# A change to a kernel

A Trainium2 kernel in Tile. Each change is traced through the code before it is run; then its result is given, and at the end why.

## The inputs

From the reference program:

~~~python
kernel_name = 'mk_pixart_resid_d1_seqx_r2_48d257'
~~~

The reference program's inputs, by name, type and shape:

~~~text
x: float32 [8, 512, 512]
ctx_1024: float32 [8, 512, 512]
cond_1024: float32 [8, 512]
L0_xcond_fusion_W: float32 [512, 1024]
L0_xcond_fusion_b: float32 [512]
L0_xcond_ln_gamma: float32 [512]
L0_xcond_ln_beta: float32 [512]
L0_ffn_W_fc: float32 [2048, 512]
L0_ffn_ln_w: float32 [2048]
L0_ffn_ln_b: float32 [2048]
L0_ffn_W_proj: float32 [512, 2048]
~~~

## The kernel

This version passes the check below.

~~~python
from contextlib import ExitStack
import concourse.bass as bass
import concourse.tile as tile
from concourse import mybir
from concourse.bass import ts
from concourse.masks import make_identity
from concourse._compat import with_exitstack
F32 = mybir.dt.float32
F32R = mybir.dt.float32r
AF = mybir.ActivationFunctionType
ALU = mybir.AluOpType
AX = mybir.AxisListType
PSUM = bass.MemoryType.PSUM
P = 128
LN_EPS = 1e-5
Q_EPS = 1e-6
CLAMP_LO = 1e-8
CLAMP_HI = 1.0 - 1e-8
@with_exitstack
def kernel_body(
    ctx: ExitStack,
    tc: tile.TileContext,
    x: bass.AP,
    gru_wT: bass.AP,
    gru_b: bass.AP,
    fus_wT: bass.AP,
    fus_b: bass.AP,
    gamma: bass.AP,
    beta: bass.AP,
    fc_wT: bass.AP,
    ffn_ln_w: bass.AP,
    ffn_ln_b: bass.AP,
    proj_wT: bass.AP,
    out: bass.AP,
):
    nc = tc.nc
    B, S, H = x.shape
    L = gru_wT.shape[0]
    F = fc_wT.shape[1]
    NC_ = H // P
    NT = S // P
    NF = F // P
    NQ = F // 512
    NP_ = NF // NC_
    TOK = 12
    const = ctx.enter_context(tc.tile_pool(name="const", bufs=1))
    small = ctx.enter_context(tc.tile_pool(name="small", bufs=8))
    wpool = ctx.enter_context(tc.tile_pool(name="wts", bufs=1))
    hp = ctx.enter_context(tc.tile_pool(name="h", bufs=6))
    dram = ctx.enter_context(tc.tile_pool(name="x1", bufs=1, space=bass.MemoryType.DRAM))
    rec = ExitStack()
    ctx.push(rec)
    fusp = rec.enter_context(tc.tile_pool(name="fus", bufs=1))
    tokp = rec.enter_context(tc.tile_pool(name="tok", bufs=TOK))
    xsp = rec.enter_context(tc.tile_pool(name="xs", bufs=9))
    stgp = rec.enter_context(tc.tile_pool(name="stg", bufs=4))
    x1 = [[dram.tile([P, H], F32, tag=f"x1_{b}_{t}", name=f"x1_{b}_{t}") for t in range(NT)] for b in range(B)]
    gw = [wpool.tile([P, NC_, H], F32, tag=f"w{l}", name=f"gw{l}") for l in range(L)]
    xs = {}
    def load_x(use, b, t, queue):
        xs[use, b, t] = xsp.tile([P, H], F32, tag="xs", name=f"x{use}_{b}_{t}")
        queue.dma_start(out=xs[use, b, t], in_=x[b, ts(t, P), :])
    def load_gw(l, queue):
        queue.dma_start(out=gw[l], in_=gru_wT[l].rearrange("(c p) h -> p c h", p=P))
    gb = const.tile([P, L, NC_], F32, name="gb")
    gam = const.tile([P, NC_], F32, name="gam")
    bet = const.tile([P, NC_], F32, name="bet")
    fb = const.tile([P, H], F32, name="fb")
    lnw = const.tile([P, NF], F32, name="lnw")
    lnb = const.tile([P, NF], F32, name="lnb")
    warm = const.tile([P, 1], F32, name="warm")
    nc.vector.memset(warm, 0.0)
    for t in range(0, NT, 2):
        load_x("n", 0, t, nc.sync)
        load_x("n", 0, t + 1, nc.scalar)
    load_gw(0, nc.scalar)
    nc.sync.dma_start(out=gb, in_=gru_b)
    for t in range(NT):
        load_x("n", 1, t, nc.sync)
    nc.sync.dma_start(out=gam, in_=gamma)
    nc.sync.dma_start(out=bet, in_=beta)
    fw = fusp.tile([P, 2 * NC_, H], F32, name="fw")
    nc.sync.dma_start(out=fb, in_=fus_b.broadcast_to([P, H]))
    nc.sync.dma_start(out=fw, in_=fus_wT.rearrange("(c p) h -> p c h", p=P))
    for l in range(1, L):
        load_gw(l, nc.sync)
    nc.sync.dma_start(out=lnw, in_=ffn_ln_w)
    nc.sync.dma_start(out=lnb, in_=ffn_ln_b)
    ident = const.tile([P, P], F32, name="ident")
    make_identity(nc, ident)
    ones = const.tile([P, P], F32, name="ones")
    nc.vector.memset(ones, 1.0)
    mhalf = const.tile([P, 1], F32, name="mhalf")
    nc.vector.memset(mhalf, -0.5)
    ngb = const.tile([P, L, NC_], F32, name="ngb")
    def stats(parts, name, rs=None):
        st = small.tile([P, NQ, 6], F32, tag="st", name=f"st_{name}")
        for i, p in enumerate(parts):
            nc.vector.bn_stats(st[:, i, :], p)
        mv = small.tile([P, 2], F32, tag="mv", name=f"mv_{name}")
        nc.vector.bn_aggr(mv, st[:, : len(parts), :].rearrange("p n s -> p (n s)"))
        ve = small.tile([P, 1], F32, tag="ve", name=f"ve_{name}")
        nc.vector.tensor_scalar(ve, mv[:, 1:2], LN_EPS, None, ALU.add)
        if rs is None:
            rs = small.tile([P, 1], F32, tag="rs", name=f"rs_{name}")
        nc.gpsimd.tensor_tensor(rs, ve, mhalf, ALU.pow)
        return mv[:, 0:1], rs
    def normalise(dst, src, mu_rs):
        nc.vector.tensor_scalar(dst, src, mu_rs[0], mu_rs[1], ALU.subtract, ALU.mult)
    def ternary(dst, w, hi_lo):
        nc.vector.tensor_scalar(dst, w, hi_lo[1], None, ALU.is_lt)
        nc.vector.scalar_tensor_tensor(dst, w, hi_lo[0], dst.bitcast(F32), ALU.is_gt, ALU.subtract)
    def fc_part(i):
        return fc_wT[ts(i % NC_, P), ts(i // NC_, 512)]
    def proj_part(i):
        return proj_wT[ts(i, P), :]
    NW = NQ * NC_
    fcq, pwq = [], []
    with rec, tc.manual_schedule():
        zp = rec.enter_context(tc.tile_pool(name="z", bufs=18))
        gp = rec.enter_context(tc.tile_pool(name="gate", bufs=3))
        ps_u = rec.enter_context(tc.tile_pool(name="ps_u", bufs=3, space=PSUM))
        ps_t = rec.enter_context(tc.tile_pool(name="ps_t", bufs=3, space=PSUM))
        ps_f = rec.enter_context(tc.tile_pool(name="ps_f", bufs=2, space=PSUM))
        nc.scalar.activation(warm, warm, AF.Sigmoid)
        now = [0]
        state = {}
        xT = {}
        rsv = {}
        turns, backs = [], []
        held = [0]
        class Tokens(list):
            def append(self, tile_):
                super().append(tile_)
                self.at = now[0] + 1
        def ready(at):
            if isinstance(at, Tokens):
                return len(at) == NT and at.at <= now[0]
            return at <= now[0] and held[0] < TOK
        def shares(cap_t, cap_b):
            mid, last = [], []
            for q, cap in ((turns, cap_t), (backs, cap_b)):
                for _ in range(cap):
                    if not q or not ready(q[0][0]):
                        break
                    take(q, mid, last)
            return mid, last
        left = {}
        def queue(q, key, at, go):
            left[key] = left.get(key, 0) + 1
            q.append((at, key, go))
        def take(q, mid, last):
            _, key, go = q.pop(0)
            left[key] -= 1
            m, e = go()
            if m is not None:
                mid.append(m)
            last.append(e)
        def need(*keys):
            while any(left.get(k) for k in keys):
                slot(None, 2, 2)
        def tokens(source, tok, rs, name):
            def go():
                src = source()
                mu, r = stats([src], name, rs)
                if tok is None:
                    return None, lambda: None
                nmr = small.tile([P, 1], F32, tag="nmr", name=f"nmr_{name}")
                held[0] += 1
                def mid():
                    nc.vector.scalar_tensor_tensor(nmr, mu, -1.0, r, ALU.mult, ALU.mult)
                def last():
                    tile_ = tokp.tile([P, H], F32, tag="tok", name=f"tok_{name}")
                    nc.scalar.activation(tile_, src, AF.Identity, bias=nmr, scale=r)
                    tok.append(tile_)
                return mid, last
            return go
        def turned(zs, t, name):
            def source():
                pt = ps_t.tile([P, H], F32, tag="pt", name=f"pt_{name}")
                for c in range(NC_):
                    nc.tensor.transpose(pt[:, ts(c, P)], zs[c][:, ts(t, P)], ident)
                return pt
            return source
        def back(toks, dst, c, affine, name):
            def go():
                pf = ps_f.tile([P, S], F32, tag="pf", name=f"pf_{name}")
                for t in range(NT):
                    nc.tensor.transpose(pf[:, ts(t, P)], toks[t][:, ts(c, P)], ident)
                if c == NC_ - 1:
                    held[0] -= NT
                def last():
                    if affine:
                        nc.scalar.activation(
                            dst()[:, c, :], pf, AF.Identity,
                            bias=bet[:, c : c + 1], scale=gam[:, c : c + 1],
                        )
                    else:
                        nc.scalar.copy(dst()[:, c, :], pf)
                return None, last
            return go
        def norm(s, zs, tag):
            toks, at = Tokens(), now[0]
            def dst():
                if s not in state:
                    state[s] = hp.tile([P, NC_, S], F32, tag="h", name=f"h_{s[0]}{s[1]}")
                return state[s]
            for t in range(NT):
                queue(turns, s, at + 2, tokens(turned(zs, t, f"{tag}_{t}"), toks, None, f"{tag}_{t}"))
            for c in range(NC_):
                queue(backs, s, toks, back(toks, dst, c, True, f"{tag}_{c}"))
        def norm_last(s, tag):
            rsv[s] = small.tile([P, NT], F32, tag="rsv", name=f"rsv_{tag}")
            zs = [state[s][:, c, :] for c in range(NC_)]
            for t in range(NT):
                queue(turns, s, now[0] + 2, tokens(turned(zs, t, f"{tag}_{t}"), None, rsv[s][:, t : t + 1], f"{tag}_{t}"))
        def norm_x(b, at, gap):
            toks = Tokens()
            def dst():
                if b not in xT:
                    xT[b] = hp.tile([P, NC_, S], F32, tag="h", name=f"xT_{b}")
                return xT[b]
            for t in range(NT):
                queue(xturns, b, at + gap * t, tokens(lambda t=t: xs["n", b, t], toks, None, f"x{b}_{t}"))
            for c in range(NC_):
                queue(xbacks, b, toks, back(toks, dst, c, False, f"x{b}_{c}"))
        xturns, xbacks = [], []
        def x_shares():
            mid, last = [], []
            for q in (xturns, xbacks):
                if q and ready(q[0][0]):
                    take(q, mid, last)
            return mid, last
        pace = [2]
        extra = []
        def slot(work=None, cap_t=1, cap_b=1):
            end = work() if work is not None else None
            mid, last = shares(cap_t, cap_b)
            m, e = x_shares()
            if end is not None:
                end(mid + m)
            else:
                for f in mid + m:
                    f()
            for f in last + e:
                f()
            if extra and now[0] % pace[0] == 0:
                extra.pop(0)()
            now[0] += 1
        def gates(h, l, o, name, scans):
            def work():
                u = ps_u.tile([P, S], F32, tag="u", name=f"u_{name}")
                for c in range(NC_):
                    nc.tensor.matmul(
                        u, lhsT=gw[l][:, c, ts(o, P)], rhs=h[:, c, :],
                        start=(c == 0), stop=(c == NC_ - 1),
                    )
                z = zp.tile([P, S], F32, tag="z", name=f"z_{name}")
                t = gp.tile([P, S], F32, tag="t", name=f"t_{name}")
                a = gp.tile([P, S], F32, tag="a", name=f"a_{name}")
                nc.scalar.activation(a, u, AF.Sigmoid, bias=ngb[:, l, o : o + 1], scale=-1.0)
                nc.scalar.activation(z, u, AF.Sigmoid, bias=gb[:, l, o : o + 1])
                nc.scalar.activation(t, u, AF.Tanh, bias=gb[:, l, o : o + 1])
                def end(mid):
                    nc.vector.tensor_scalar(a, a, CLAMP_HI, CLAMP_LO, ALU.min, ALU.max)
                    nc.vector.tensor_tensor(z, z, t, ALU.mult)
                    for f in mid:
                        f()
                    scans(a, z)
                return end
            return work
        def scan(dst, a, z, backward):
            d = slice(None, None, -1) if backward else slice(None)
            nc.vector.tensor_tensor_scan(dst[:, d], a[:, d], z[:, d], 0.0, ALU.mult, ALU.add)
        def first_layer(b, cap=1):
            need(b)
            zf, zb = [], []
            h = xT[b]
            for o in range(NC_):
                def scans(a, z, o=o):
                    f = zp.tile([P, S], F32, tag="z", name=f"zf_{b}_{o}")
                    scan(f, a, z, False)
                    scan(z, a, z, True)
                    zf.append(f)
                    zb.append(z)
                slot(gates(h, 0, o, f"{b}_0_{o}", scans), cap, cap)
            state[b, 0] = xT.pop(b)
            now[0] -= 1
            norm((b, 0), zf, f"{b}0_0")
            norm((b, 1), zb, f"{b}1_0")
            now[0] += 1
        def layer(s, l, cap=1):
            need(s)
            zs = []
            h = state[s]
            for o in range(NC_):
                def scans(a, z, o=o):
                    scan(z, a, z, s[1] == 1)
                    zs.append(z)
                    if l < L - 1:
                        nc.vector.tensor_tensor(z, z, h[:, o, :], ALU.add)
                    elif o == NC_ - 1:
                        for c in range(NC_):
                            nc.vector.tensor_tensor(h[:, c, :], zs[c], h[:, c, :], ALU.add)
                slot(gates(h, l, o, f"{s[0]}{s[1]}_{l}_{o}", scans), cap, cap)
            now[0] -= 1
            if l < L - 1:
                norm(s, zs, f"{s[0]}{s[1]}_{l}")
            else:
                norm_last(s, f"{s[0]}{s[1]}_{l}")
            now[0] += 1
        def fusion(b):
            need((b, 0), (b, 1))
            hs = [state.pop((b, 0)), state.pop((b, 1))]
            rs = [rsv.pop((b, 0)), rsv.pop((b, 1))]
            for t in range(NT):
                def work(t=t):
                    xt = xs["f", b, t]
                    nc.vector.tensor_tensor(xt, xt, fb, ALU.add)
                    pus = []
                    for d in range(2):
                        pu = ps_u.tile([P, H], F32, tag="u", name=f"pu_{b}_{t}_{d}")
                        for c in range(NC_):
                            nc.tensor.matmul(
                                pu, lhsT=hs[d][:, c, ts(t, P)], rhs=fw[:, d * NC_ + c, :],
                                start=(c == 0), stop=(c == NC_ - 1),
                            )
                        pus.append(pu)
                    def end(mid):
                        for f in mid:
                            f()
                        for d in range(2):
                            nc.vector.scalar_tensor_tensor(
                                xt, pus[d], rs[d][:, t : t + 1], xt, ALU.mult, ALU.add
                            )
                        nc.sync.dma_start(out=x1[b][t], in_=xt)
                    return end
                slot(work, 2, 2)
        sums = {n: const.tile([P, NW], F32, name=f"sums_{n}") for n in ("fc", "pw")}
        limits = {}
        def staged(part, i, name):
            w = stgp.tile([P, 512], F32, tag="stg", name=f"{name}_{i}")
            nc.sync.dma_start(out=w, in_=part(i))
            return w
        def absolute(part, i, name):
            w = staged(part, i, f"{name}a")
            nc.scalar.activation(w, w, AF.Abs, accum_out=sums[name][:, i : i + 1])
        def total(name):
            tot = const.tile([P, 1], F32, name=f"tot_{name}")
            nc.vector.tensor_reduce(tot, sums[name], AX.X, ALU.add)
            return tot
        def threshold(name, tot):
            pth = ps_u.tile([P, 512], F32, tag="u", name=f"pth_{name}")
            nc.tensor.matmul(pth[:, 0:1], lhsT=ones, rhs=tot, start=True, stop=True)
            absmean = const.tile([P, 1], F32, name=f"absmean_{name}")
            nc.vector.tensor_scalar(absmean, pth[:, 0:1], 1.0 / (H * F), Q_EPS, ALU.mult, ALU.add)
            hi = const.tile([P, 1], F32, name=f"hi_{name}")
            nc.vector.tensor_scalar(hi, absmean, 0.5, None, ALU.mult)
            lo = const.tile([P, 1], F32, name=f"lo_{name}")
            nc.vector.tensor_scalar(lo, absmean, -0.5, None, ALU.mult)
            limits[name] = (hi, lo)
        def quantised(made, part, i, name, new):
            if i % NC_ == 0:
                made.append(new(i // NC_))
            w = staged(part, i, f"{name}b")
            ternary(made[-1][:, i % NC_, :], w, limits[name])
        def new_fc(i):
            return wpool.tile([P, NC_, 512], F32R, tag=f"w{i}", name=f"fcq{i}")
        def new_pw(i):
            return hp.tile([P, NP_, 512], F32R, tag="h", name=f"pwq{i}")
        def fold_beta():
            pb = ps_u.tile([P, H], F32, tag="u", name="pb")
            for k in range(2 * NC_):
                c = k % NC_
                nc.tensor.matmul(
                    pb, lhsT=bet[:, c : c + 1].broadcast_to([P, P]), rhs=fw[:, k, :],
                    start=(k == 0), stop=(k == 2 * NC_ - 1),
                )
            def end(mid):
                for f in mid:
                    f()
                nc.vector.tensor_tensor(fb, pb, fb, ALU.add)
                for k in range(2 * NC_):
                    c = k % NC_
                    nc.vector.tensor_scalar(fw[:, k, :], fw[:, k, :], gam[:, c : c + 1], None, ALU.mult)
            return end
        def fold_mean(d):
            pm = ps_u.tile([P, H], F32, tag="u", name=f"pm_{d}")
            for c in range(NC_):
                nc.tensor.matmul(
                    pm, lhsT=ones, rhs=fw[:, d * NC_ + c, :], start=(c == 0), stop=(c == NC_ - 1),
                )
            def end(mid):
                for f in mid:
                    f()
                for c in range(NC_):
                    w = fw[:, d * NC_ + c, :]
                    nc.vector.scalar_tensor_tensor(w, pm, -1.0 / H, w, ALU.mult, ALU.add)
            return end
        def load_pair(use, b):
            for t in range(NT):
                load_x(use, b, t, nc.sync)
        def freed(l):
            for i in range(l * NC_, (l + 1) * NC_):
                extra.append(lambda i=i: quantised(fcq, fc_part, i, "fc", new_fc))
            if l < 2:
                for i in range(l * NC_, (l + 1) * NC_):
                    extra.append(lambda i=i: quantised(pwq, proj_part, i, "pw", new_pw))
        def start_x(b):
            srcs = [xs["n", b, t] for t in range(NT)]
            found = [stats([s], f"x{b}_{t}") for t, s in enumerate(srcs)]
            toks = Tokens()
            for t in range(NT):
                tile_ = tokp.tile([P, H], F32, tag="tok", name=f"tok_x{b}_{t}")
                if t == NT - 1:
                    normalise(tile_, srcs[t], found[t])
                else:
                    nmr = small.tile([P, 1], F32, tag="nmr", name=f"nmr_x{b}_{t}")
                    nc.vector.scalar_tensor_tensor(nmr, found[t][0], -1.0, found[t][1], ALU.mult, ALU.mult)
                    nc.scalar.activation(tile_, srcs[t], AF.Identity, bias=nmr, scale=found[t][1])
                toks.append(tile_)
            held[0] += NT
            xT[b] = hp.tile([P, NC_, S], F32, tag="h", name=f"xT_{b}")
            return [back(toks, lambda: xT[b], c, False, f"x{b}_{c}") for c in range(NC_)]
        for go in start_x(0):
            go()[1]()
        for go in start_x(1):
            queue(xbacks, 1, 0, go)
        nc.vector.tensor_scalar(ngb, gb, -1.0, None, ALU.mult)
        first_layer(0)
        first_layer(1, 2)
        slot(fold_beta, 2, 2)
        for b in range(0, B, 2):
            last_pair = b + 2 == B
            if b == 0:
                for name, part in (("fc", fc_part), ("pw", proj_part)):
                    for i in range(NW):
                        extra.append(lambda n=name, p=part, i=i: absolute(p, i, n))
                    tots = []
                    extra.append(lambda n=name, tots=tots: tots.append(total(n)))
                    extra.append(lambda n=name, tots=tots: threshold(n, tots[0]))
            for l in range(1, L):
                if last_pair:
                    pace[0] = 1
                    freed(l - 1)
                for s in ((b, 0), (b, 1), (b + 1, 0), (b + 1, 1)):
                    if l == L - 1 and not last_pair and s[1] == 0:
                        norm_x(s[0] + 2, now[0], 1)
                    if l == L - 2 and not last_pair and s[1] == 1:
                        load_pair("n", s[0] + 2)
                    layer(s, l, 2 if s[0] == 0 and l == 1 else 1)
                    if s[0] == 1 and l == 1:
                        slot(lambda d=s[1]: fold_mean(d))
            if last_pair:
                freed(L - 1)
            load_pair("f", b)
            if not last_pair:
                first_layer(b + 2)
            load_pair("f", b + 1)
            fusion(b)
            if not last_pair:
                first_layer(b + 3)
            fusion(b + 1)
        while extra:
            extra.pop(0)()
        for i in range(2 * NC_, NW):
            quantised(pwq, proj_part, i, "pw", new_pw)
    xpool = ctx.enter_context(tc.tile_pool(name="xres", bufs=3))
    pwp = ctx.enter_context(tc.tile_pool(name="rows", bufs=1))
    xres = {}
    tokp = ctx.enter_context(tc.tile_pool(name="ytok", bufs=4))
    ypool = ctx.enter_context(tc.tile_pool(name="y", bufs=2))
    gpool = ctx.enter_context(tc.tile_pool(name="g", bufs=2))
    accp = ctx.enter_context(tc.tile_pool(name="acc", bufs=1))
    ps_h = ctx.enter_context(tc.tile_pool(name="ps_h", bufs=2, space=PSUM))
    ps_x = ctx.enter_context(tc.tile_pool(name="ps_x", bufs=2, space=PSUM))
    ps_o = ctx.enter_context(tc.tile_pool(name="ps_o", bufs=1, space=PSUM))
    parts = []
    for v, name in ((lnw, "lnw"), (lnb, "lnb")):
        hi = const.tile([P, NF], F32R, name=f"{name}_hi")
        lo = const.tile([P, NF], F32R, name=f"{name}_lo")
        nc.vector.tensor_copy(hi, v)
        nc.vector.tensor_tensor(lo, v, hi.bitcast(F32), ALU.subtract)
        parts.append((hi, lo))
    def block_in(b):
        xres[b] = xpool.tile([P, NT, H], F32, tag="x1", name=f"xr{b}")
        for t in range(NT):
            nc.sync.dma_start(out=xres[b][:, t, :], in_=x1[b][t])
        srcs = [xres[b][:, t, :] for t in range(NT)]
        found = [stats([s], f"y{b}_{t}") for t, s in enumerate(srcs)]
        toks = []
        for t in range(NT):
            tok = tokp.tile([P, H], F32, tag="tok", name=f"ytok_{b}_{t}")
            normalise(tok, srcs[t], found[t])
            toks.append(tok)
        hi = ypool.tile([P, NC_, S], F32R, tag="yhi", name=f"yhi_{b}")
        lo = ypool.tile([P, NC_, S], F32R, tag="ylo", name=f"ylo_{b}")
        for c in range(NC_):
            px = ps_x.tile([P, S], F32, tag="px", name=f"py_{b}_{c}")
            for t in range(NT):
                nc.tensor.transpose(px[:, ts(t, P)], toks[t][:, ts(c, P)], ident)
            nc.scalar.copy(hi[:, c, :], px)
            nc.vector.tensor_tensor(lo[:, c, :], px, hi.bitcast(F32)[:, c, :], ALU.subtract)
        return hi, lo
    ys = {0: block_in(0), 1: block_in(1)}
    rows = []
    for (hi, lo), name in zip(parts, ("c1", "c2")):
        pc = ps_x.tile([P, H], F32, tag="px", name=f"p_{name}")
        for k in range(NF):
            for i, part in enumerate((hi, lo)):
                nc.tensor.matmul(
                    pc, lhsT=part[:, k : k + 1].broadcast_to([P, P]), rhs=pwq[k // NP_][:, k % NP_, :],
                    start=(k == 0 and i == 0), stop=(k == NF - 1 and i == 1),
                )
        row = pwp.tile([P, H], F32, tag=name, name=name)
        nc.scalar.copy(row, pc)
        rows.append(row)
    c1, c2 = rows
    def ffn(b):
        yhi, ylo = ys.pop(b)
        for t in range(NT):
            xt = xres[b][:, t, :]
            nc.gpsimd.tensor_tensor(xt, xt, c2, ALU.add)
        po = [ps_o.tile([P, H], F32, tag=f"po{t}", name=f"po_{b}_{t}") for t in range(NT)]
        acc = accp.tile([P, S], F32, tag="acc", name=f"acc_{b}")
        acc2 = accp.tile([P, S], F32, tag="acc2", name=f"acc2_{b}")
        def fc(k):
            ph = ps_h.tile([P, S], F32, tag="ph", name=f"ph_{b}_{k}")
            for c in range(NC_):
                w = fcq[k // NP_][:, c, ts(k % NP_, P)]
                nc.tensor.matmul(ph, lhsT=w, rhs=yhi[:, c, :], start=(c == 0), stop=False)
                nc.tensor.matmul(ph, lhsT=w, rhs=ylo[:, c, :], start=False, stop=(c == NC_ - 1))
            g = gpool.tile([P, S], F32, tag="g", name=f"g_{b}_{k}")
            nc.scalar.activation(g, ph, AF.Gelu)
            ghi = gpool.tile([P, S], F32R, tag="ghi", name=f"ghi_{b}_{k}")
            nc.scalar.activation(ghi, g, AF.Copy, scale=lnw[:, k : k + 1])
            sq = gpool.tile([P, S], F32, tag="sq", name=f"sq_{b}_{k}")
            nc.scalar.activation(sq, g, AF.Square)
            glo = gpool.tile([P, S], F32R, tag="glo", name=f"glo_{b}_{k}")
            nc.vector.scalar_tensor_tensor(
                glo, g, lnw[:, k : k + 1], ghi.bitcast(F32), ALU.mult, ALU.subtract
            )
            return g, sq, ghi, glo
        prev = None
        for k in range(NF + 1):
            cur = fc(k) if k < NF else None
            if prev is not None:
                g, sq, ghi, glo = prev
                kp = k - 1
                for t in range(NT):
                    for i, part in enumerate((ghi, glo)):
                        nc.tensor.matmul(
                            po[t], lhsT=part[:, ts(t, P)], rhs=pwq[kp // NP_][:, kp % NP_, :],
                            start=(kp == 0 and i == 0), stop=(kp == NF - 1 and i == 1),
                        )
                if kp == 0:
                    first = (g, sq)
                elif kp == 1:
                    nc.vector.tensor_tensor(acc, first[0], g, ALU.add)
                    nc.vector.tensor_tensor(acc2, first[1], sq, ALU.add)
                else:
                    nc.vector.tensor_tensor(acc, acc, g, ALU.add)
                    nc.vector.tensor_tensor(acc2, acc2, sq, ALU.add)
            prev = cur
        pst = ps_x.tile([P, 512], F32, tag="px", name=f"pst_{b}")
        for t in range(NT):
            for i, v in enumerate((acc, acc2)):
                nc.tensor.matmul(
                    pst[:, 2 * t + i : 2 * t + i + 1], lhsT=v[:, ts(t, P)], rhs=ones[:, 0:1],
                    start=True, stop=True,
                )
        sums = small.tile([P, NT, 2], F32, tag="sums", name=f"sums_{b}")
        nc.vector.tensor_scalar(
            sums, pst[:, 0 : 2 * NT].rearrange("p (t i) -> p t i", i=2), 1.0 / F, None, ALU.mult
        )
        nmu = small.tile([P, NT], F32, tag="nmu", name=f"nmu_{b}")
        nc.vector.tensor_scalar(nmu, sums[:, :, 0], -1.0, None, ALU.mult)
        var = small.tile([P, NT], F32, tag="var", name=f"var_{b}")
        nc.vector.tensor_tensor(var, nmu, sums[:, :, 0], ALU.mult)
        nc.vector.tensor_tensor(var, var, sums[:, :, 1], ALU.add)
        nc.vector.tensor_scalar(var, var, 0.0, LN_EPS, ALU.max, ALU.add)
        rsg = small.tile([P, NT], F32, tag="rsg", name=f"rsg_{b}")
        nc.gpsimd.tensor_tensor(rsg, var, mhalf.broadcast_to([P, NT]), ALU.pow)
        for t in range(NT):
            xt = xres[b][:, t, :]
            cen = gpool.tile([P, H], F32, tag="sq", name=f"cen_{b}_{t}")
            nc.vector.scalar_tensor_tensor(cen, c1, nmu[:, t : t + 1], po[t], ALU.mult, ALU.add)
            nc.vector.scalar_tensor_tensor(xt, cen, rsg[:, t : t + 1], xt, ALU.mult, ALU.add)
            nc.sync.dma_start(out=out[b, ts(t, P), :], in_=xt)
    for b in range(B):
        ffn(b)
        if b + 2 < B:
            ys[b + 2] = block_in(b + 2)
def kernel(**inputs):
    import numpy as _np
    import concourse.bacc as _bacc
    import concourse.tile as _tile
    from concourse.bass_utils import run_bass_kernel_spmd as _run
    L = 4
    def cols(v):
        return v.reshape(-1, P).T
    x = _np.asarray(inputs["x"])
    cond = _np.asarray(inputs["cond_1024"])[:L]
    laid = {
        "x": x,
        "gru_wT": _np.asarray(inputs["ctx_1024"])[:L].transpose(0, 2, 1),
        "gru_b": cond.reshape(L, -1, P).transpose(2, 0, 1),
        "fus_wT": _np.asarray(inputs["L0_xcond_fusion_W"]).T,
        "fus_b": _np.asarray(inputs["L0_xcond_fusion_b"]).reshape(1, -1),
        "gamma": cols(_np.asarray(inputs["L0_xcond_ln_gamma"])),
        "beta": cols(_np.asarray(inputs["L0_xcond_ln_beta"])),
        "fc_wT": _np.asarray(inputs["L0_ffn_W_fc"]).T,
        "ffn_ln_w": cols(_np.asarray(inputs["L0_ffn_ln_w"])),
        "ffn_ln_b": cols(_np.asarray(inputs["L0_ffn_ln_b"])),
        "proj_wT": _np.asarray(inputs["L0_ffn_W_proj"]).T,
    }
    nc = _bacc.Bacc("TRN2", target_bir_lowering=False, num_devices=1)
    arrays, args = {}, []
    for name, a in laid.items():
        a = _np.ascontiguousarray(a)
        arrays[f"in_{name}_dram"] = a
        args.append(
            nc.dram_tensor(f"in_{name}_dram", a.shape, mybir.dt.from_np(a.dtype), kind="ExternalInput").ap()
        )
    args.append(nc.dram_tensor("out_0_dram", x.shape, F32, kind="ExternalOutput").ap())
    with _tile.TileContext(nc) as tc:
        kernel_body(tc, *args)
    r = _run(nc, [arrays], core_ids=[0])
    return r.results[0]["out_0_dram"]
~~~

## The check

Each version is built for the chip and then run in the instruction-level simulator with its race detector on. The run must end, and the outputs must be finite and agree with the reference within bounds. A version can fail by a data race, a semaphore race, a deadlock, NaN or inf, wrong values, a read of memory that it has not written, or a refusal by the build. The simulator fills memory that was never written with NaN and refuses most reads of bytes that still belong to an earlier tile. Tile gives a tile its slot at its first write; tiles of one tag take their slots in the order in which the code first writes them, while other ready work may be reordered; a deadlock over slots is found when the kernel is built. The race detector takes semaphore waits and drains, with what follows from them, as order. Queue order serves between TensorE's matmuls and transposes, except in the row-tile case below; on another engine it does not order a compute instruction's write after an earlier compute instruction's read, whatever the distance. It also counts as data races, when nothing orders them, two engines on one PSUM bank and 32-partition quadrant, reads included; two matmuls from different row tiles of one tiling mode into one bank and quadrant; and two Pool instructions in which different Q7 cores both read or both write the same 16 partitions, the cores being counted from each operand's start partition. A wait on an engine's compute instruction covers its earlier compute instructions. Most reads of SBUF or PSUM bytes last written under another tensor's name are refused, padding included.

## Change 1, to the kernel above

~~~diff
--- before.py
+++ after.py
@@ -48,11 +48,13 @@
     wpool = ctx.enter_context(tc.tile_pool(name="wts", bufs=1))
     hp = ctx.enter_context(tc.tile_pool(name="h", bufs=6))
     dram = ctx.enter_context(tc.tile_pool(name="x1", bufs=1, space=bass.MemoryType.DRAM))
+    tokp = ctx.enter_context(tc.tile_pool(name="tok", bufs=TOK))
+    xsp = ctx.enter_context(tc.tile_pool(name="xs", bufs=9))
+    zp = ctx.enter_context(tc.tile_pool(name="z", bufs=16))
+    ps_f = ctx.enter_context(tc.tile_pool(name="ps_f", bufs=2, space=PSUM))
     rec = ExitStack()
     ctx.push(rec)
     fusp = rec.enter_context(tc.tile_pool(name="fus", bufs=1))
-    tokp = rec.enter_context(tc.tile_pool(name="tok", bufs=TOK))
-    xsp = rec.enter_context(tc.tile_pool(name="xs", bufs=9))
     stgp = rec.enter_context(tc.tile_pool(name="stg", bufs=4))
     x1 = [[dram.tile([P, H], F32, tag=f"x1_{b}_{t}", name=f"x1_{b}_{t}") for t in range(NT)] for b in range(B)]
     gw = [wpool.tile([P, NC_, H], F32, tag=f"w{l}", name=f"gw{l}") for l in range(L)]
@@ -114,14 +116,28 @@
         return fc_wT[ts(i % NC_, P), ts(i // NC_, 512)]
     def proj_part(i):
         return proj_wT[ts(i, P), :]
+    def load_y(b):
+        for t in range(NT):
+            xs["y", b, t] = xsp.tile([P, H], F32, tag="xs", name=f"xy_{b}_{t}")
+            nc.sync.dma_start(out=xs["y", b, t], in_=x1[b][t])
+    ys = {}
+    def y_chunk(b, toks, c, px):
+        for t in range(NT):
+            nc.tensor.transpose(px[:, ts(t, P)], toks[t][:, ts(c, P)], ident)
+        def split():
+            hi = zp.tile([P, S], F32R, tag="z", name=f"yhi_{b}_{c}")
+            lo = zp.tile([P, S], F32R, tag="z", name=f"ylo_{b}_{c}")
+            nc.scalar.copy(hi, px)
+            nc.vector.tensor_tensor(lo, px, hi.bitcast(F32), ALU.subtract)
+            ys.setdefault(b, []).append((hi, lo))
+        return split
     NW = NQ * NC_
     fcq, pwq = [], []
-    with rec, tc.manual_schedule():
-        zp = rec.enter_context(tc.tile_pool(name="z", bufs=18))
+    ctx.enter_context(tc.manual_schedule())
+    with rec:
         gp = rec.enter_context(tc.tile_pool(name="gate", bufs=3))
         ps_u = rec.enter_context(tc.tile_pool(name="ps_u", bufs=3, space=PSUM))
         ps_t = rec.enter_context(tc.tile_pool(name="ps_t", bufs=3, space=PSUM))
-        ps_f = rec.enter_context(tc.tile_pool(name="ps_f", bufs=2, space=PSUM))
         nc.scalar.activation(warm, warm, AF.Sigmoid)
         now = [0]
         state = {}
@@ -224,6 +240,20 @@
                 queue(xturns, b, at + gap * t, tokens(lambda t=t: xs["n", b, t], toks, None, f"x{b}_{t}"))
             for c in range(NC_):
                 queue(xbacks, b, toks, back(toks, dst, c, False, f"x{b}_{c}"))
+        def norm_y(b):
+            toks = Tokens()
+            def turn_back(c):
+                def go():
+                    pf = ps_f.tile([P, S], F32, tag="pf", name=f"py_{b}_{c}")
+                    last = y_chunk(b, toks, c, pf)
+                    if c == NC_ - 1:
+                        held[0] -= NT
+                    return None, last
+                return go
+            for t in range(NT):
+                queue(xturns, ("y", b), 0, tokens(lambda t=t: xs["y", b, t], toks, None, f"y{b}_{t}"))
+            for c in range(NC_):
+                queue(xbacks, ("y", b), toks, turn_back(c))
         xturns, xbacks = [], []
         def x_shares():
             mid, last = [], []
@@ -448,6 +478,10 @@
                         norm_x(s[0] + 2, now[0], 1)
                     if l == L - 2 and not last_pair and s[1] == 1:
                         load_pair("n", s[0] + 2)
+                    if last_pair and s == (b, 1) and l == L - 2:
+                        load_y(0)
+                    if last_pair and s == (b, 0) and l == L - 1:
+                        norm_y(0)
                     layer(s, l, 2 if s[0] == 0 and l == 1 else 1)
                     if s[0] == 1 and l == 1:
                         slot(lambda d=s[1]: fold_mean(d))
@@ -460,137 +494,157 @@
             fusion(b)
             if not last_pair:
                 first_layer(b + 3)
+            if last_pair:
+                for i in range(2 * NC_, 3 * NC_):
+                    extra.append(lambda i=i: quantised(pwq, proj_part, i, "pw", new_pw))
             fusion(b + 1)
         while extra:
             extra.pop(0)()
-        for i in range(2 * NC_, NW):
+        for i in range(3 * NC_, NW):
             quantised(pwq, proj_part, i, "pw", new_pw)
-    xpool = ctx.enter_context(tc.tile_pool(name="xres", bufs=3))
-    pwp = ctx.enter_context(tc.tile_pool(name="rows", bufs=1))
-    xres = {}
-    tokp = ctx.enter_context(tc.tile_pool(name="ytok", bufs=4))
-    ypool = ctx.enter_context(tc.tile_pool(name="y", bufs=2))
-    gpool = ctx.enter_context(tc.tile_pool(name="g", bufs=2))
-    accp = ctx.enter_context(tc.tile_pool(name="acc", bufs=1))
-    ps_h = ctx.enter_context(tc.tile_pool(name="ps_h", bufs=2, space=PSUM))
-    ps_x = ctx.enter_context(tc.tile_pool(name="ps_x", bufs=2, space=PSUM))
-    ps_o = ctx.enter_context(tc.tile_pool(name="ps_o", bufs=1, space=PSUM))
-    parts = []
-    for v, name in ((lnw, "lnw"), (lnb, "lnb")):
-        hi = const.tile([P, NF], F32R, name=f"{name}_hi")
-        lo = const.tile([P, NF], F32R, name=f"{name}_lo")
-        nc.vector.tensor_copy(hi, v)
-        nc.vector.tensor_tensor(lo, v, hi.bitcast(F32), ALU.subtract)
-        parts.append((hi, lo))
-    def block_in(b):
-        xres[b] = xpool.tile([P, NT, H], F32, tag="x1", name=f"xr{b}")
+    gpool = ctx.enter_context(tc.tile_pool(name="g", bufs=3, reuse_waits="tile"))
+    partp = ctx.enter_context(tc.tile_pool(name="parts", bufs=4, reuse_waits="tile"))
+    accp = ctx.enter_context(tc.tile_pool(name="acc", bufs=1, reuse_waits="tile"))
+    ps_x = ctx.enter_context(tc.tile_pool(name="ps_x", bufs=2, space=PSUM, reuse_waits="tile"))
+    ps_o = ctx.enter_context(tc.tile_pool(name="ps_o", bufs=1, space=PSUM, reuse_waits="tile"))
+    LAG = 2
+    comb = hp.tile([P, NF, 4, 32], F32R, tag="h", name="comb")
+    for i, v in enumerate((lnw, lnb)):
+        v = v.unsqueeze(2).broadcast_to([P, NF, 32])
+        nc.vector.tensor_copy(comb[:, :, 2 * i, :], v)
+        nc.vector.tensor_tensor(comb[:, :, 2 * i + 1, :], v, comb[:, :, 2 * i, :].bitcast(F32), ALU.subtract)
+    pick = []
+    for i in range(2):
+        s = const.tile([P, P], F32, name=f"pick{i}")
+        nc.vector.memset(s, 0.0)
+        for j in range(2):
+            r = 64 * i + 32 * j
+            nc.vector.memset(s[r : r + 1, :], 1.0)
+        pick.append(s)
+    rows = {}
+    def row_piece(i):
+        if i < NC_:
+            if i == 0:
+                rows["p"] = ps_x.tile([P, H], F32, tag="px", name="prow")
+            for k in range(i * NP_, (i + 1) * NP_):
+                nc.tensor.matmul(
+                    rows["p"], lhsT=comb[:, k, :, :].rearrange("p i r -> p (i r)"),
+                    rhs=pwq[k // NP_][:, k % NP_, :], start=(k == 0), stop=(k == NF - 1),
+                )
+        elif i == NC_:
+            rows["s"] = tokp.tile([P, H], F32, tag="tok", name="srow")
+            nc.scalar.copy(rows["s"], rows["p"])
+        else:
+            j = i - NC_ - 1
+            pr = ps_x.tile([P, H], F32, tag="px", name=f"prow{j}")
+            nc.tensor.matmul(pr, lhsT=pick[j], rhs=rows["s"], start=True, stop=True)
+            rows[j] = accp.tile([P, H], F32, tag=f"row{j}", name=f"row{j}")
+            nc.scalar.copy(rows[j], pr)
+    acc, po, first, stat = {}, {}, {}, {}
+    def fc(b, k):
+        ph = ps_f.tile([P, S], F32, tag="pf", name=f"ph_{b}_{k}")
+        for c in range(NC_):
+            w = fcq[k // NP_][:, c, ts(k % NP_, P)]
+            for i in range(2):
+                nc.tensor.matmul(
+                    ph, lhsT=w, rhs=ys[b][c][i], start=(c == 0 and i == 0), stop=(c == NC_ - 1 and i == 1),
+                )
+        g = gpool.tile([P, S], F32, tag="g", name=f"g_{b}_{k}")
+        nc.scalar.activation(g, ph, AF.Gelu)
+        sq = gpool.tile([P, S], F32, tag="sq", name=f"sq_{b}_{k}")
+        nc.scalar.activation(sq, g, AF.Square)
+        ghi = partp.tile([P, S], F32R, tag="ghi", name=f"ghi_{b}_{k}")
+        nc.scalar.activation(ghi, g, AF.Copy, scale=lnw[:, k : k + 1])
+        if k == 0:
+            first[b] = (g, sq)
+        else:
+            if k == 1:
+                acc[b] = [accp.tile([P, S], F32, tag=f"acc{i}", name=f"acc{i}_{b}") for i in range(2)]
+            for i, v in enumerate((g, sq)):
+                nc.vector.tensor_tensor(acc[b][i], first[b][i] if k == 1 else acc[b][i], v, ALU.add)
+        glo = partp.tile([P, S], F32R, tag="glo", name=f"glo_{b}_{k}")
+        nc.vector.scalar_tensor_tensor(
+            glo, g, lnw[:, k : k + 1], ghi.bitcast(F32), ALU.mult, ALU.subtract
+        )
+        return ghi, glo
+    def proj(b, k, *parts):
+        if k == 0:
+            po[b] = [ps_o.tile([P, H], F32, tag=f"po{t}", name=f"po_{b}_{t}") for t in range(NT)]
         for t in range(NT):
-            nc.sync.dma_start(out=xres[b][:, t, :], in_=x1[b][t])
-        srcs = [xres[b][:, t, :] for t in range(NT)]
-        found = [stats([s], f"y{b}_{t}") for t, s in enumerate(srcs)]
-        toks = []
-        for t in range(NT):
-            tok = tokp.tile([P, H], F32, tag="tok", name=f"ytok_{b}_{t}")
-            normalise(tok, srcs[t], found[t])
-            toks.append(tok)
-        hi = ypool.tile([P, NC_, S], F32R, tag="yhi", name=f"yhi_{b}")
-        lo = ypool.tile([P, NC_, S], F32R, tag="ylo", name=f"ylo_{b}")
-        for c in range(NC_):
-            px = ps_x.tile([P, S], F32, tag="px", name=f"py_{b}_{c}")
-            for t in range(NT):
-                nc.tensor.transpose(px[:, ts(t, P)], toks[t][:, ts(c, P)], ident)
-            nc.scalar.copy(hi[:, c, :], px)
-            nc.vector.tensor_tensor(lo[:, c, :], px, hi.bitcast(F32)[:, c, :], ALU.subtract)
-        return hi, lo
-    ys = {0: block_in(0), 1: block_in(1)}
-    rows = []
-    for (hi, lo), name in zip(parts, ("c1", "c2")):
-        pc = ps_x.tile([P, H], F32, tag="px", name=f"p_{name}")
-        for k in range(NF):
-            for i, part in enumerate((hi, lo)):
+            for i, part in enumerate(parts):
                 nc.tensor.matmul(
-                    pc, lhsT=part[:, k : k + 1].broadcast_to([P, P]), rhs=pwq[k // NP_][:, k % NP_, :],
+                    po[b][t], lhsT=part[:, ts(t, P)], rhs=pwq[k // NP_][:, k % NP_, :],
                     start=(k == 0 and i == 0), stop=(k == NF - 1 and i == 1),
                 )
-        row = pwp.tile([P, H], F32, tag=name, name=name)
-        nc.scalar.copy(row, pc)
-        rows.append(row)
-    c1, c2 = rows
-    def ffn(b):
-        yhi, ylo = ys.pop(b)
+    def token_stats(b):
+        su = small.tile([P, 2, NT], F32, tag="su", name=f"su_{b}")
+        for i, v in enumerate(acc.pop(b)):
+            pst = ps_x.tile([P, 512], F32, tag="px", name=f"pst_{b}_{i}")
+            for t in range(NT):
+                nc.tensor.transpose(pst[:, ts(t, P)], v[:, ts(t, P)], ident)
+            nc.vector.tensor_reduce(su[:, i, :], pst.rearrange("p (t f) -> p t f", t=NT), AX.X, ALU.add)
+        nc.vector.tensor_scalar(su, su, 1.0 / F, None, ALU.mult)
+        var = small.tile([P, NT], F32, tag="var", name=f"var_{b}")
+        nc.vector.tensor_tensor(var, su[:, 0, :], su[:, 0, :], ALU.mult)
+        nc.vector.tensor_tensor(var, su[:, 1, :], var, ALU.subtract)
+        nc.vector.tensor_scalar(var, var, 0.0, LN_EPS, ALU.max, ALU.add)
+        rs = small.tile([P, NT], F32, tag="rsg", name=f"rsg_{b}")
+        nc.gpsimd.tensor_tensor(rs, var, mhalf.broadcast_to([P, NT]), ALU.pow)
+        def last():
+            nmr = small.tile([P, NT], F32, tag="nmrg", name=f"nmrg_{b}")
+            nc.vector.scalar_tensor_tensor(nmr, su[:, 0, :], -1.0, rs, ALU.mult, ALU.mult)
+            for t in range(NT):
+                xt = xs["y", b, t]
+                nc.vector.scalar_tensor_tensor(xt, rows[0], nmr[:, t : t + 1], xt, ALU.mult, ALU.add)
+        stat[b] = rs
+        return last
+    def finish(b):
         for t in range(NT):
-            xt = xres[b][:, t, :]
-            nc.gpsimd.tensor_tensor(xt, xt, c2, ALU.add)
-        po = [ps_o.tile([P, H], F32, tag=f"po{t}", name=f"po_{b}_{t}") for t in range(NT)]
-        acc = accp.tile([P, S], F32, tag="acc", name=f"acc_{b}")
-        acc2 = accp.tile([P, S], F32, tag="acc2", name=f"acc2_{b}")
-        def fc(k):
-            ph = ps_h.tile([P, S], F32, tag="ph", name=f"ph_{b}_{k}")
-            for c in range(NC_):
-                w = fcq[k // NP_][:, c, ts(k % NP_, P)]
-                nc.tensor.matmul(ph, lhsT=w, rhs=yhi[:, c, :], start=(c == 0), stop=False)
-                nc.tensor.matmul(ph, lhsT=w, rhs=ylo[:, c, :], start=False, stop=(c == NC_ - 1))
-            g = gpool.tile([P, S], F32, tag="g", name=f"g_{b}_{k}")
-            nc.scalar.activation(g, ph, AF.Gelu)
-            ghi = gpool.tile([P, S], F32R, tag="ghi", name=f"ghi_{b}_{k}")
-            nc.scalar.activation(ghi, g, AF.Copy, scale=lnw[:, k : k + 1])
-            sq = gpool.tile([P, S], F32, tag="sq", name=f"sq_{b}_{k}")
-            nc.scalar.activation(sq, g, AF.Square)
-            glo = gpool.tile([P, S], F32R, tag="glo", name=f"glo_{b}_{k}")
-            nc.vector.scalar_tensor_tensor(
-                glo, g, lnw[:, k : k + 1], ghi.bitcast(F32), ALU.mult, ALU.subtract
-            )
-            return g, sq, ghi, glo
-        prev = None
-        for k in range(NF + 1):
-            cur = fc(k) if k < NF else None
-            if prev is not None:
-                g, sq, ghi, glo = prev
-                kp = k - 1
-                for t in range(NT):
-                    for i, part in enumerate((ghi, glo)):
-                        nc.tensor.matmul(
-                            po[t], lhsT=part[:, ts(t, P)], rhs=pwq[kp // NP_][:, kp % NP_, :],
-                            start=(kp == 0 and i == 0), stop=(kp == NF - 1 and i == 1),
-                        )
-                if kp == 0:
-                    first = (g, sq)
-                elif kp == 1:
-                    nc.vector.tensor_tensor(acc, first[0], g, ALU.add)
-                    nc.vector.tensor_tensor(acc2, first[1], sq, ALU.add)
-                else:
-                    nc.vector.tensor_tensor(acc, acc, g, ALU.add)
-                    nc.vector.tensor_tensor(acc2, acc2, sq, ALU.add)
-            prev = cur
-        pst = ps_x.tile([P, 512], F32, tag="px", name=f"pst_{b}")
-        for t in range(NT):
-            for i, v in enumerate((acc, acc2)):
-                nc.tensor.matmul(
-                    pst[:, 2 * t + i : 2 * t + i + 1], lhsT=v[:, ts(t, P)], rhs=ones[:, 0:1],
-                    start=True, stop=True,
-                )
-        sums = small.tile([P, NT, 2], F32, tag="sums", name=f"sums_{b}")
-        nc.vector.tensor_scalar(
-            sums, pst[:, 0 : 2 * NT].rearrange("p (t i) -> p t i", i=2), 1.0 / F, None, ALU.mult
-        )
-        nmu = small.tile([P, NT], F32, tag="nmu", name=f"nmu_{b}")
-        nc.vector.tensor_scalar(nmu, sums[:, :, 0], -1.0, None, ALU.mult)
-        var = small.tile([P, NT], F32, tag="var", name=f"var_{b}")
-        nc.vector.tensor_tensor(var, nmu, sums[:, :, 0], ALU.mult)
-        nc.vector.tensor_tensor(var, var, sums[:, :, 1], ALU.add)
-        nc.vector.tensor_scalar(var, var, 0.0, LN_EPS, ALU.max, ALU.add)
-        rsg = small.tile([P, NT], F32, tag="rsg", name=f"rsg_{b}")
-        nc.gpsimd.tensor_tensor(rsg, var, mhalf.broadcast_to([P, NT]), ALU.pow)
-        for t in range(NT):
-            xt = xres[b][:, t, :]
-            cen = gpool.tile([P, H], F32, tag="sq", name=f"cen_{b}_{t}")
-            nc.vector.scalar_tensor_tensor(cen, c1, nmu[:, t : t + 1], po[t], ALU.mult, ALU.add)
-            nc.vector.scalar_tensor_tensor(xt, cen, rsg[:, t : t + 1], xt, ALU.mult, ALU.add)
+            xt = xs["y", b, t]
+            nc.vector.scalar_tensor_tensor(xt, po[b][t], stat[b][:, t : t + 1], xt, ALU.mult, ALU.add)
             nc.sync.dma_start(out=out[b, ts(t, P), :], in_=xt)
-    for b in range(B):
-        ffn(b)
-        if b + 2 < B:
-            ys[b + 2] = block_in(b + 2)
+    found, ytok = {}, {}
+    def y_stats(b, t):
+        if t < NT:
+            mu, rs = stats([xs["y", b, t]], f"y{b}_{t}")
+            found[t] = (mu, rs)
+        if t > 0:
+            mu, rs = found.pop(t - 1)
+            nmr = small.tile([P, 1], F32, tag="nmr", name=f"nmr_y{b}_{t}")
+            nc.vector.scalar_tensor_tensor(nmr, mu, -1.0, rs, ALU.mult, ALU.mult)
+            tok = tokp.tile([P, H], F32, tag="tok", name=f"ytok_{b}_{t}")
+            nc.scalar.activation(tok, xs["y", b, t - 1], AF.Identity, bias=nmr, scale=rs)
+            ytok.setdefault(b, []).append(tok)
+    waiting = []
+    for j in range(B * NF + LAG):
+        b, k = divmod(j, NF)
+        late = []
+        if b < B:
+            waiting.append((b, k, *fc(b, k)))
+        if k == 0 and b > 0:
+            late.append(token_stats(b - 1))
+        if b == 0 and 2 <= k < 2 + NC_ + 3:
+            row_piece(k - 2)
+        if b + 1 < B and k >= NF - NC_:
+            px = ps_x.tile([P, S], F32, tag="px", name=f"py_{b + 1}_{k}")
+            late.append(y_chunk(b + 1, ytok[b + 1], k - (NF - NC_), px))
+        if j >= LAG:
+            done = waiting.pop(0)
+            proj(*done)
+        for f in late:
+            f()
+        if j >= LAG and done[1] == NF - 1:
+            finish(done[0])
+        if b < B:
+            at = 10 if b == 0 else 3
+            if at <= k < at + NT:
+                xt = xs["y", b, k - at]
+                nc.vector.tensor_tensor(xt, xt, rows[1], ALU.add)
+            if b + 1 < B:
+                if k == 5:
+                    load_y(b + 1)
+                if 7 <= k <= 7 + NT:
+                    y_stats(b + 1, k - 7)
 def kernel(**inputs):
     import numpy as _np
     import concourse.bacc as _bacc
~~~

### Trace

1. The diff, hunk by hunk.
 - Pools: `tok` (12), `xs` (9), `z` (18 becomes 16) and `ps_f` (2) move from `rec` to `ctx`, so they outlive the recurrence.
 - Helpers: `load_y` takes NT tiles of tag "xs" and loads `x1[b][t]` on `nc.sync`. `y_chunk` transposes into a given PSUM tile and takes two "z" tiles per chunk.
 - `manual_schedule()` is entered on `ctx`, so it covers the FFN as well.
 - `norm_y` queues y tokens and chunks on `xturns` and `xbacks`, with `ps_f` for the transposes.
 - Main loop: `load_y(0)` before layer L-2 of (b,1) in the last pair, and `norm_y(0)` before layer L-1 of (b,0).
 - `pwq` number 2 is filled from `extra` during `fusion(b + 1)`; number 3 stays after it.
 - The FFN is rewritten: `comb` in tag "h", the selector tiles `pick`, `row_piece`, `fc`, `proj`, `token_stats`, `finish`, `y_stats`, and a software pipeline with LAG 2. Residuals live in `xs["y", b, t]`.

2. Sizes. `staged` copies `proj_wT[ts(i, P), :]` into a [P, 512] tile, so H = 512 and NC_ = 4. `kernel` sets L = 4. The tags `w{i}` shared by `gw` and `fcq` suggest NQ = 4, F = 2048, NF = 16, NP_ = 4. The old PSUM plan (`ps_h` 2, `ps_x` 2, one bank per `po{t}`) fills 8 banks at NT = 4. The new `pst.rearrange("p (t f) -> p t f", t=NT)` over 512 written columns also needs NT = 4, so S = 512. `load_y(0)` must follow `fusion(0)`, so B is at least 4 and the first pair is not the last.

3. PSUM. During the recurrence: `ps_f` 2 + `ps_u` 3 + `ps_t` 3 = 8 banks. During the FFN: `ps_f` 2 + `ps_x` 2 + `po` 4 = 8. Both fit, given that `ps_u` and `ps_t` leave with `rec`.

4. Tag "h", 6 slots. In the last pair four states plus `pwq` 0 and 1 make 6. Does `pwq` 2 find a slot? Its entries are appended after `fusion(b)`, which popped the two states of b and issued their last matmul reads, so two slots free up. After `fusion(b + 1)` come `pwq` 3 and `comb`: five tiles in all. Closed by the position of the `extra.append` after `fusion(b)`.

5. Tag "z", 16 slots. Two successive layers hold at most 4 + 4 + 1 tiles: the turns begin two slots after a layer's end and run one per slot, and a slot's `work()` writes its z before that slot's turn. `norm_y(0)` adds 8 held tiles during layer L-1. Layer L-1 adds its z's into h and queues turns on `state`, so its z tiles drop at the layer's end. The z's of layer L-2 of (b+1,1) are still awaiting turns for a while, but the y tiles arrive one chunk (two tiles) per slot, starting only once four tokens exist. At the fourth chunk roughly 8 + 4 + a few are live, near but within 16. In the FFN, y of b and of b+1 are 8 + 8 = 16, and y of b+2 first appears at k = 12 of b+1, after `fc(b, 15)`. No fault is pinned here.

6. Tag "xs", 9 slots. The users in the last pair, in code order:
 - `load_y(0)` at l = L-2, s = (b,1): 4 tiles. How long do they live? `norm_y(0)` reads them for tokens, but the FFN reads them again: `xt = xs["y", b, k - at]` with `tensor_tensor(xt, xt, rows[1], ALU.add)`, then `token_stats`'s `last`, then `finish(0)` with the DMA to `out`. So all 4 are live through the whole rest of the recurrence.
 - The "n" loads of this pair were consumed by `norm_x` in the previous pair's last layer, so they are released.
 - `load_pair("f", b)`: 4 tiles, 8 live.
 - `load_pair("f", b + 1)`: 4 more, 12 wanted against 9.

7. Does any release come before the tenth tile? In the last pair the lines run `load_pair("f", b)`, the skipped `first_layer`, `load_pair("f", b + 1)`, then `fusion(b)`. The first tile of b+1 takes slot nine. The second has to reuse a slot from {y0 tiles, f tiles of b, f tile 0 of b+1}. An f tile of b is last used by `nc.sync.dma_start(out=x1[b][t], in_=xt)` inside `fusion(b)`, after the load in the code and on the same `nc.sync` queue. A y0 tile is last used in `finish(0)`, further on. The f tile of b+1 is last used in `fusion(b + 1)`. Every candidate's release is therefore behind the load that waits for it.

8. Could the scheduler run `fusion(b)` ahead of the waiting load? The loop is under `tc.manual_schedule()`, which the name and the hand-interleaved slots show to keep the written order; its definition is not printed. In that order the sync queue holds load f(b+1, 1) waiting for the store of f(b, 0), which stands behind it on the same queue: a cycle. The text before the change needs 4 + 4 = 8 of 9 at this spot, because no y tile existed, so it had no such wait. For non-last pairs the same 8 holds: the `norm_x` turns, one per slot, have read the "n" tiles during layer L-1.

9. Remaining places. `load_y(0)` reads `x1[0]`, stored by `fusion(0)` in an earlier pair. `load_y(b + 1)` at k = 5 holds 4 + 4 "xs" tiles, and `finish(b)` comes at k = 1 of the next batch, so that loop fits. The `pick` memsets start at partitions 0, 32, 64 and 96, and all 128 rows of each `pick` are zeroed first. `comb` puts hi and lo of each vector in 32-wide groups, and `pick[i]` sums rows 64i and 64i+32, which gives c1 and c2. `rows[1]` is written at k = 8 and read from k = 10; `rows[0]` is written at k = 7 and read in `token_stats`. The variance and the factor `-mu*rs` agree with the removed formula. What `reuse_waits="tile"` does is not printed.

10. Weighing. The "xs" count is 12 live tiles against 9 slots with every release behind the waiting load. It is certain under written order, independent of data, and met while slots are assigned, before any value could be wrong. The forecast is a deadlock over slots, found at build. The remaining doubt lies in the unseen behaviour of `manual_schedule`.

Verdict before the run: it deadlocks (chance of passing: 10 in 100).

### Result

The version deadlocked.

~~~text
DeadlockException: Deadlock detected!
Tile xf_7_1_10075 (needed by I-10076, InstDMACopy from kernel.py::64) is waiting for a slot of tag 'xs' of pool 'xs' (bufs=9); all of that tag's slots are held by xf_6_0_10065, xf_6_1_10067, xf_6_2_10069, xf_6_3_10071, xf_7_0_10073, xy_0_0_8968, xy_0_1_8970, xy_0_2_8972, xy_0_3_8974.
Tile pu_6_2_1_10160 (needed by I-10161, InstMatmult from kernel.py::354) is waiting for a slot of tag 'u' of pool 'ps_u' (bufs=3); all of that tag's slots are held by pu_6_1_0_10113, pu_6_1_1_10118, pu_6_2_0_10155.
If the tiles on a line above must be live at the same time, raise bufs= for their tag or give some of them another tag.
  line 680, in kernel: with _tile.TileContext(nc) as tc:
~~~

## Trying a fix

Steps 6 and 7 found it: `xf_7_1` is their tenth tile, and the nine holders are their four `xy_0` tiles, four `xf_6` tiles and `xf_7_0`. The `ps_u` line follows from that stall. A repair must place releases ahead of the load; reordering needs no extra space.

~~~diff
--- before.py
+++ after.py
@@ -491,6 +491,6 @@
             if not last_pair:
                 first_layer(b + 2)
+            fusion(b)
             load_pair("f", b + 1)
-            fusion(b)
             if not last_pair:
                 first_layer(b + 3)
~~~

The first `xf_7` tile takes slot nine; the next three wait for stores of `xf_6` tiles that now stand earlier on `nc.sync`. At most 4 + 4 + 1 slots are held, and `fusion(b + 1)` still follows its loads. No space is added. Tags "h" (6) and "z" (16) recount within bounds through the FFN. The remaining risk is a fault there that this deadlock hid, such as the effect of `reuse_waits`. Chance of passing: 80 in 100.

The patched version passed the check.

The pass confirms that the build now finds slots for tag "xs" and that no second fault shows in the check; the patched version was not run on a chip. The patch cures the fault for the check, and no other place needs mending. It moves the load in every pair, also where 8 of 9 fitted, and so gives up issuing the b + 1 residual loads ahead of `fusion(b)`. The words that a repair must place releases ahead of the load are too strict: the message also names more `bufs=` or another tag.

## Why change 1 failed

The rule follows from the check's text, by which Tile gives a tile its slot at its first write: a slot has to be released before the tile that waits for it can be written. In the written order a release behind the waiting load on `nc.sync` cannot come first. Before the change, no y tiles lay in "xs" there, so 4 + 4 = 8 fitted the 9 slots although the load stood ahead of `fusion(b)`.

On a chip. The build stops while the instructions are being ordered, so no program exists and nothing reaches a chip.

The trace in hindsight. One bound in step 5 is false as stated: `first_layer` takes two "z" tiles per slot, eight in all, so after `first_layer(0)` the first slot of `first_layer(1, 2)` already brings the count to 10, above 4 + 4 + 1. That is still within 16 and has no part in this failure. Steps 6 to 8 decided it, and the forecast of a deadlock over slots was borne out.

Step 8 rested on the name `manual_schedule` and the hand-interleaved slots; the definition is not printed. The deadlock, and the pass once the load was moved, are consistent with the written order being kept. The trace did not foresee the `ps_u` wait, which adds no separate cause.

The "roughly 8 + 4 + a few" count of step 5 was left loose. The patched version passes with the same "z" slots, so that doubt is settled for the build and the simulator. The unprinted `reuse_waits="tile"` of step 9 also stands in the patched version.

To carry over. When a change keeps tiles of a shared tag alive across a phase, recount that tag's live tiles wherever later tiles of it are first written, and check whether every release that could free a slot depends on the waiting write, by data or by standing behind it on a queue.
